# A change to a kernel

A Trainium2 kernel in raw Bass. Each change is traced through the code before it is run; then its result is given, and at the end why.

## The inputs

The reference program's inputs, by name, type and shape:

~~~text
x: float32 [8, 100, 512]
ctx_512: float32 [8, 361, 128]
L0_attn_w_qkv: float32 [1536, 512]
L0_attn_w_swiglu: float32 [4096, 512]
L0_attn_w_out: float32 [512, 2048]
L0_xattn_Wq: float32 [512, 512]
L0_xattn_Wkv_expand: float32 [1024, 128]
L0_xattn_Wout: float32 [512, 512]
L0_ffn_SU_ug: float32 [512]
L0_ffn_SU_dp: float32 [2048]
L0_ffn_Wscale_ug: float32 [4096]
L0_ffn_Wscale_dp: float32 [512]
L0_ffn_W_up: float32 [2048, 512]
L0_ffn_W_gate: float32 [2048, 512]
L0_ffn_W_down: float32 [512, 2048]
L1_attn_wq: float32 [512, 512]
L1_attn_wk: float32 [64, 512]
L1_attn_wv: float32 [64, 512]
L1_attn_wo: float32 [512, 512]
L1_attn_bq: float32 [512]
L1_attn_bk: float32 [64]
L1_attn_bv: float32 [64]
L1_xattn_Wq: float32 [2048, 512]
L1_xattn_w_kc_q: float32 [16, 128, 384]
L1_xattn_w_kc_kv: float32 [16, 128, 128]
L1_xattn_W_qr: float32 [16, 384, 64]
L1_xattn_W_kr: float32 [16, 128, 64]
L1_xattn_Wo: float32 [512, 2048]
L1_ffn_gate_w: float32 [512, 16]
L1_ffn_expert_bias: float32 [16]
L1_ffn_shared_gate_w: float32 [512, 256]
L1_ffn_shared_up_w: float32 [512, 256]
L1_ffn_shared_down_w: float32 [256, 512]
L1_ffn_experts_gate_up: float32 [16, 512, 512]
L1_ffn_experts_down: float32 [16, 256, 512]
L2_attn_W_qkv: float32 [1536, 512]
L2_attn_W_proj: float32 [512, 512]
L2_xattn_Wq: float32 [2048, 512]
L2_xattn_w_kc_q: float32 [16, 128, 384]
L2_xattn_w_kc_kv: float32 [16, 128, 128]
L2_xattn_W_qr: float32 [16, 384, 64]
L2_xattn_W_kr: float32 [16, 128, 64]
L2_xattn_Wo: float32 [512, 2048]
L2_ffn_A: float32 [8, 64, 512]
L2_ffn_B: float32 [8, 512, 64]
L2_ffn_Wr: float32 [8, 512]
L2_ffn_br: float32 [8]
L3_attn_wq: float32 [512, 512]
L3_attn_wk: float32 [512, 512]
L3_attn_wv: float32 [512, 512]
L3_attn_wo: float32 [512, 512]
L3_attn_bern_u: float32 [1, 16]
L3_xattn_Wq: float32 [512, 512]
L3_xattn_Wkv_expand: float32 [1024, 128]
L3_xattn_Wout: float32 [512, 512]
L3_ffn_gate_w: float32 [64, 512]
L3_ffn_gu_w: float32 [64, 256, 512]
L3_ffn_dp_w: float32 [64, 512, 128]
L3_ffn_sh_gate_w: float32 [128, 512]
L3_ffn_sh_up_w: float32 [128, 512]
L3_ffn_sh_down_w: float32 [512, 128]
L3_ffn_sh_gate1_w: float32 [1, 512]
~~~

## The kernel

This version passes the check below. Parts that the changes do not touch are left out, as marked.

~~~python
import numpy as np
import concourse.bass as bass
from concourse import mybir
ALU = mybir.AluOpType
ACT = mybir.ActivationFunctionType
F32 = mybir.dt.float32
U32 = mybir.dt.uint32
AX = mybir.AxisListType
NB, S, L, T, H2 = 8, 100, 361, 800, 400
SLOT, RING = 2048, 6
ARENA = 25600
NEG = -1.0e30
def fm(w):
    o, i = w.shape
    m = min(128, o)
    return w.reshape(o // m, m, i // 128, 128).transpose(3, 0, 2, 1).reshape(128, -1)
def tm(w):
    o, i = w.shape
    return w.T.reshape(i // 128, 128, o).transpose(1, 0, 2).reshape(128, -1)
def col(v):
    return v.reshape(-1, 128).T
def rows(v):
    return np.broadcast_to(v.reshape(1, -1), (128, v.size))
# ... lines 24 to 33 left out
def rope32(pos, div):
# ... lines 35 to 37 left out
    else:
        inv = (np.float32(10000.0) ** (-np.arange(half, dtype=np.float32) / np.float32(half))).astype(np.float32)
    ang = (np.asarray(pos, np.float32)[None, :] * inv[:, None]).astype(np.float32)
    c, s = np.cos(ang), np.sin(ang)
    c = np.tile(np.concatenate([c, c], 0), (4, 1))
    s = np.tile(np.concatenate([-s, s], 0), (4, 1))
    return c.astype(np.float32), s.astype(np.float32)
def rope_mla(n, dim):
    inv = (np.float32(1.0) / np.float32(10000.0) ** (np.arange(0, dim, 2, dtype=np.float32) / np.float32(dim))).astype(np.float32)
    f = (np.arange(n, dtype=np.float32)[:, None] * inv[None, :]).astype(np.float32)
    return np.repeat(np.cos(f), 2, -1).T.astype(np.float32), np.repeat(np.sin(f), 2, -1).T.astype(np.float32)
def shape_constants():
    c = {}
    c["ident"] = np.eye(128, dtype=np.float32)
    c["mean"] = np.full((128, 128), 1.0 / 512, np.float32)
# ... lines 53 to 59 left out
    sg = np.where(np.arange(128) < 64, -1.0, 1.0).astype(np.float32)[:, None]
# ... lines 61 to 63 left out
    partner = (np.arange(384) + 192) % 384
    sign = np.where(partner < 192, -1.0, 1.0).astype(np.float32)[:, None]
    c["cosq"] = co[perm].reshape(3, 128, S).transpose(1, 0, 2).reshape(128, -1)
    c["sinq"] = (si[partner] * sign)[perm].reshape(3, 128, S).transpose(1, 0, 2).reshape(128, -1)
    cm = np.zeros((128, S), np.float32)
    cm[:S] = np.where(np.arange(S)[:, None] >= np.arange(S)[None, :], 0.0, NEG)
    c["causal"] = cm
    e = np.zeros((128, S), np.float32)
    e[S - 1] = 1.0
    c["lastrow"] = e
    c["iota"] = rows(np.arange(64, dtype=np.float32))
    sel = np.zeros((128, 4, 128), np.float32)
    for k in range(4):
        for p in range(128):
            sel[2 * k + p // 64, k, p] = 1.0
    c["sel8"] = sel.reshape(128, -1)
# ... lines 80 to 85 stand in the diff
    b = np.arange(384).reshape(6, 64)
    return np.concatenate([np.concatenate([b[t], b[t + 3]]) for t in range(3)])
PARAMS = {
    "su": (4, lambda i: col(i["L0_ffn_SU_ug"])),
    "sud": (16, lambda i: col(i["L0_ffn_SU_dp"])),
    "wsu": (16, lambda i: col(i["L0_ffn_Wscale_ug"][:2048])),
    "wsg": (16, lambda i: col(i["L0_ffn_Wscale_ug"][2048:])),
    "wsd": (4, lambda i: col(i["L0_ffn_Wscale_dp"])),
    "bq": (4, lambda i: col(i["L1_attn_bq"])),
    "bk": (2, lambda i: col(np.tile(i["L1_attn_bk"].reshape(2, 1, 32), (1, 4, 1)).reshape(-1))),
    "bv": (64, lambda i: rows(i["L1_attn_bv"])),
    "g1w": (64, lambda i: tm(i["L1_ffn_gate_w"].T)),
    "g1b": (16, lambda i: rows(i["L1_ffn_expert_bias"])),
    "wr": (32, lambda i: tm(i["L2_ffn_Wr"])),
    "br": (8, lambda i: rows(i["L2_ffn_br"])),
    "bern": (16, lambda i: rows(i["L3_attn_bern_u"])),
    "g3w": (260, lambda i: tm(np.concatenate([i["L3_ffn_gate_w"], i["L3_ffn_sh_gate1_w"]]))),
}
class Tok:
    def __init__(self, sem, val):
        self.sem, self.val = sem, val
class Eng:
    def __init__(self, name, sem):
        self.name, self.sem, self.n, self.q, self.met = name, sem, 0, [], {}
    def wait(self, *toks):
        for t in toks:
            if t is None:
                continue
            if isinstance(t, (list, tuple)):
                self.wait(*t)
                continue
            if self.met.get(id(t.sem), 0) < t.val:
                self.met[id(t.sem)] = t.val
                self.q.append((t, None, False))
    def do(self, fn, *toks, inc=True):
        self.wait(*toks)
        self.q.append((None, fn, inc))
        if inc:
            self.n += 1
            return Tok(self.sem, self.n)
    def now(self):
        return Tok(self.sem, self.n) if self.n else None
    def flush(self, eng):
        for t, fn, inc in self.q:
            if t is not None:
                eng.wait_ge(t.sem, t.val)
            else:
                i = fn(eng)
                if inc:
                    i.then_inc(self.sem, 1)
class Piece:
    def __init__(self, ap, tok, n, pack):
        self.ap, self.tok, self.n, self.pack, self.rel = ap, tok, n, pack, None
def pipeline(n, *stages):
    for t in range(n + len(stages) - 1):
        for s in range(len(stages) - 1, -1, -1):
            if 0 <= t - s < n:
                stages[s](t - s)
def bc(ap, shape, axis=1):
    return ap.unsqueeze(axis).to_broadcast(shape)
class K:
    def __init__(self, nc, stack, layers):
        self.nc, self.layers = nc, layers
        en = stack.enter_context
        self.sem = lambda name: en(nc.semaphore(name))
        self.pe, self.act, self.dve, self.pool = (Eng(n, self.sem("s_" + n)) for n in ("pe", "act", "dve", "pool"))
        self.sp = Eng("sp", self.sem("s_sp"))
        sb = lambda name, n: en(nc.sbuf_tensor(name, [128, n], F32))
        self.W = sb("W", RING * SLOT)
        self.wsem = [self.sem(f"s_w{i}") for i in range(RING)]
        self.loads = []
        self.consts = shape_constants()
        self.cw = sum(v.shape[1] for v in self.consts.values()) + sum(n for n, _ in PARAMS.values())
        self.C = sb("C", self.cw)
        self.c, at = {}, 0
        for k, v in self.consts.items():
            self.c[k] = self.C[:, at:at + v.shape[1]]
            at += v.shape[1]
        for k, (n, _) in PARAMS.items():
            self.c[k] = self.C[:, at:at + n]
            at += n
        self.X = sb("X", 4 * T)
        self.x = self.X[:, :].rearrange("p (c t) -> p c t", c=4)
        self.CX = sb("CX", T)
        self.KF = sb("KF", NB * L)
        self.KT = sb("KT", NB * 3 * 128)
        self.A = sb("A", ARENA)
        self.small = sb("small", 832)
        self.P = [en(nc.psum_tensor(f"P{i}", [128, 512], F32)) for i in range(8)]
        self.free = [None] * 8
        self.nb = 0
        self.s_in = [self.sem(f"s_in{i}") for i in range(4)]
# ... lines 178 to 183 stand in the diff
        v = self.A[:, at:at + n]
        if len(shape) == 2:
            return v.rearrange("p (a b) -> p a b", a=shape[0])
        if len(shape) == 3:
            return v.rearrange("p (a b c) -> p a b c", a=shape[0], b=shape[1])
        return v
    def load(self, n, pack):
        assert n <= SLOT
        i = len(self.loads)
        s = i % RING
        if i >= RING:
            assert self.loads[i - RING].rel is not None, "the ring's slot is not released"
        p = Piece(self.W[:, s * SLOT:s * SLOT + n], Tok(self.wsem[s], 16 * (i // RING + 1)), n, pack)
        self.loads.append(p)
        return p
    def bank(self):
        b = self.nb % 8
        self.nb += 1
        assert self.free[b] != "busy", b
        self.pe.wait(self.free[b])
        self.free[b] = "busy"
        return b
    def barrier(self):
        es = (self.pe, self.act, self.dve, self.pool)
        now = [e.now() for e in es]
        for e in es:
            e.wait(*now)
    def mm(self, out, lhsT, rhs, start, stop, *toks, inc=False):
        return self.pe.do(lambda e: e.matmul(out, lhsT, rhs, start=start, stop=stop), *toks, inc=inc)
    def tr(self, out, in_, n, *toks, inc=False):
        idn = self.c["ident"][0:n, 0:n]
        return self.pe.do(lambda e: e.transpose(out, in_, idn), *toks, inc=inc)
    def chain(self, out, pairs, *toks):
        self.pe.wait(*toks)
        n = len(pairs)
        for i, (a, b) in enumerate(pairs):
            t = self.mm(out, a, b, i == 0, i == n - 1, inc=i == n - 1)
        return t
    def copy(self, eng, out, in_, *toks):
        if eng is self.act:
            return eng.do(lambda e: e.activation(out, in_, ACT.Copy), *toks)
        return eng.do(lambda e: e.tensor_copy(out, in_), *toks)
    def af(self, out, in_, func, *toks, **kw):
        return self.act.do(lambda e: e.activation(out, in_, func, **kw), *toks)
    def tt(self, out, a, b, op, *toks, eng=None):
        return (eng or self.dve).do(lambda e: e.tensor_tensor(out, a, b, op), *toks)
    def ts(self, out, a, s1, s2, o0, o1, *toks, eng=None):
        if o1 is None:
            return (eng or self.dve).do(lambda e: e.tensor_scalar(out, a, s1, None, o0), *toks)
        return (eng or self.dve).do(lambda e: e.tensor_scalar(out, a, s1, s2, o0, o1), *toks)
    def stt(self, out, a, s, b, o0, o1, *toks):
        return self.dve.do(lambda e: e.scalar_tensor_tensor(out=out, in0=a, scalar=s, in1=b, op0=o0, op1=o1), *toks)
    def rec(self, out, a, *toks):
        return self.dve.do(lambda e: e.reciprocal(out, a), *toks)
    def red(self, out, a, op, *toks, negate=None):
        return self.dve.do(lambda e: e.tensor_reduce(out, a, AX.X, op, negate=negate), *toks)
    def hs(self, h):
        return slice(H2 * h, H2 * h + H2)
    def rstd(self, src, sq, r, eps, h, *toks):
        hs = self.hs(h)
# ... lines 244 to 247 left out
        self.free[b] = t
# ... lines 249 to 258 left out
    def project(self, w, rhs, rt, kc, ms, evac, wt=None):
# ... lines 260 to 265 left out
    def full(self, name, sel, src, rt, evac, nm=4):
# ... lines 267 to 276 left out
    def l0_attn(self):
        self.barrier()
        x = self.x
        SQ, R, XN = self.ar(0, 4, T), self.ar(3200, T), self.ar(4000, 4, T)
# ... lines 281 to 287 left out
        done = {}
# ... lines 289 to 294 left out
        self.barrier()
# ... lines 296 to 316 left out
        G = self.ar(23200, 2, H2)
        self.barrier()
# ... lines 319 to 321 left out
        for g in range(8):
# ... lines 323 to 325 left out
            for m in range(2):
                for h in range(2):
                    hs = self.hs(h)
                    bu, bg = self.bank(), self.bank()
                    tu = self.chain(self.P[bu][:, 0:H2], [(w[:, m, k, :], Q[:, k, hs]) for k in range(4)], yt[h], p.tok)
                    tg = self.chain(self.P[bg][:, 0:H2], [(w[:, 2 + m, k, :], Q[:, k, hs]) for k in range(4)])
# ... lines 332 to 337 left out
        Z, zt = self.ar(4000, 4, T), [None, None]
# ... lines 339 to 346 left out
    def heads32(self, name, qt, kt, V, vt, nk, mask, at, out, group, special=None):
        scale = float(np.float32(1.0) / np.sqrt(np.float32(32)))
        E = [self.ar(at + 1600 * i, 16, S) for i in range(2)]
# ... lines 350 to 352 left out
        st = {}
# ... lines 354 to 377 left out
        def turn(b):
            e, pt = E[b % 2], PT[b % 2]
            for g in range(4):
                k = self.bank()
                ps = self.P[k][0:nk, 0:4 * S].rearrange("p (a b) -> p a b", a=4)
                for j in range(4):
                    t = self.tr(ps[:, j, :], e[0:S, 4 * g + j, 0:nk], S, st["e", b], inc=j == 3)
                st["pt", b] = t
                t = self.copy(self.act if g % 2 else self.dve, pt[0:nk, 4 * g:4 * g + 4, :], ps, t, st.get(("pv", b - 2)))
                self.free[k] = t
                st["c", b, g] = t
# ... lines 389 to 420 left out
    def values_tm(self, V, w, wt, src, heads, rt, bias=None, nk=S):
        ones = self.dve.do(lambda e: e.memset(V[0:nk, :, :, 32], 1.0))
# ... lines 423 to 437 left out
    def xattn(self, pre):
        self.barrier()
        Q, Kk, V = self.ar(0, 4, T), self.ar(3200, 4, T), self.ar(6400, NB, 16 * 33)
        V = V.rearrange("p b (h d) -> p b h d", h=16)
# ... lines 442 to 457 left out
        p.rel = self.pe.now()
        self.full(pre + "Wq", lambda w: w, self.x, self.xt, eq)
        self.pe.wait(qd[-1], kd[-1])
# ... lines 461 to 464 left out
    def out_proj(self, name, OT, ot):
        Z, zt = self.ar(0, 4, T), [None, None]
        self.dve.wait(self.pe.now())
        self.full(name, lambda w: w, OT, ot, self.add_residual(Z, zt))
        self.act.wait(self.pe.now())
        self.layernorm(Z, self.ar(3200, 4, T), self.ar(6400, T), zt)
    def rope(self, src, n, cos, sin, tmp, st, width):
        out = []
        for m in range(n):
            for h in range(2):
# ... lines 475 to 481 left out
                t1 = self.tt(tm4, p4, bc(sin, [128, 4, S]), ALU.mult, t)
                self.free[b] = t1
                t2 = self.tt(s4, s4, bc(cos, [128, 4, S]), ALU.mult, t)
# ... lines 485 to 487 left out
    def l1_attn(self):
        self.barrier()
        pre = "L1_attn_"
        Q, Kk, V = self.ar(0, 4, T), self.ar(3200, 2, T), self.ar(6400, NB, 66)
        V = V.rearrange("p b (h d) -> p b h d", h=2)
        p = self.load(1280, lambda i: np.concatenate(
            [fm(np.tile(i[pre + "wk"].reshape(2, 1, 32, 512), (1, 4, 1, 1)).reshape(256, 512)), tm(i[pre + "wv"])], 1))
# ... lines 495 to 506 left out
        p.rel = self.pe.now()
# ... lines 508 to 511 left out
        self.pe.wait(t)
# ... lines 513 to 516 left out
    def l2_attn(self):
        self.barrier()
        pre = "L2_attn_"
        Q, Kk, V = self.ar(0, 4, T), self.ar(3200, 4, T), self.ar(6400, NB, 16 * 33)
        V = V.rearrange("p b (h d) -> p b h d", h=16)
        dst, done = [Q, Kk], []
# ... lines 523 to 530 left out
        p.rel = self.pe.now()
        self.pe.wait(done[-1])
# ... lines 533 to 536 left out
    def l3_attn(self):
        self.barrier()
        pre = "L3_attn_"
        SB, NK = 10, 60
        Q, Kk, V = self.ar(0, 4, T), self.ar(3200, 4, T), self.ar(6400, NB, 16 * 33)
        V = V.rearrange("p b (h d) -> p b h d", h=16)
        dst, done = [Q, Kk], {}
# ... lines 544 to 557 left out
        p.rel = self.pe.now()
# ... lines 559 to 562 left out
        KS = self.ar(10624, 4, NB * NK).rearrange("p c (b k) -> p c b k", b=NB)
        ks = Kk.rearrange("p c (b s) -> p c b s", b=NB)
        for c in range(4):
            self.copy(self.dve, KS[:, c, :, 0:SB], ks[:, c, :, 0:SB], t)
            t2 = self.copy(self.dve, KS[:, c, :, SB:NK], ks[:, c, :, 50:S], t)
        self.pe.wait(t2)
# ... lines 569 to 590 left out
    def prep(self):
        CF = self.ar(0, NB, L)
# ... lines 593 to 595 left out
        self.pe.wait(self.ic)
        last = {}
        for b in range(NB):
            k = self.bank()
            t = self.mm(self.P[k][:, 0:L], self.c["swap128"], CF[:, b, :], True, True, self.ik2, inc=True)
            t1 = self.tt(tmp[:, b % 2, :], self.P[k][:, 0:L], self.c["sink"], ALU.mult, t)
            self.free[k] = t1
            t2 = self.tt(kf[:, b, :], CF[:, b, :], self.c["cosk"], ALU.mult, t)
# ... lines 604 to 611 left out
    def mla(self, pre, roped):
        self.barrier()
# ... lines 614 to 616 left out
        Z = self.ar(0, 4, T)
# ... lines 618 to 622 left out
        MH = self.ar(15936, 2, 128)
# ... lines 624 to 626 left out
        sm = self.small
        perm = q384() if roped else np.arange(384)
        part = (perm + 192) % 384
        zt = [None, None]
        for hg in range(4):
# ... lines 632 to 634 left out
            self.barrier()
            for hh in range(4):
# ... lines 637 to 666 left out
                if not roped:
# ... lines 668 to 670 left out
                    tm_ = self.copy(self.dve, MH[:, h % 2, :], self.P[k][:, 0:128], t)
# ... lines 672 to 700 left out
            self.barrier()
            st = {}
# ... lines 703 to 715 left out
            def turn(b):
                pm = Pm[:, b % 2, :].rearrange("p (a l) -> p a l", a=4)
                pt = PT[:, b % 2, :].rearrange("p (j c) -> p j c", j=3)
                for j in range(3):
                    n = min(128, L - 128 * j)
                    k = self.bank()
                    for hh in range(4):
                        t = self.tr(self.P[k][0:n, S * hh:S * hh + S], pm[0:S, hh, 128 * j:128 * j + n], S, st["p", b], inc=hh == 3)
                    st["pt", b] = t
                    t = self.copy(self.act if j == 1 else self.dve, pt[0:n, j, :], self.P[k][0:n, 0:H2], t, st.get(("pv", b - 2)))
                    self.free[k] = t
                    st["c", b, j] = t
# ... lines 728 to 751 left out
            base = x if hg == 0 else Z
# ... lines 753 to 756 left out
        self.barrier()
        self.layernorm(Z, self.ar(3200, 4, T), self.ar(6400, T), zt)
    def l0_ffn(self):
        self.barrier()
# ... lines 761 to 763 left out
        XH = self.ar(20992, 4, T)
# ... lines 765 to 776 left out
        src, dst = B1, B2
        t = bt[-2:]
        for lev in range(4):
            s = 1 << lev
            for base in range(0, 16, 2 * s):
                a, b_ = src[:, base:base + s, :], src[:, base + s:base + 2 * s, :]
                self.tt(dst[:, base:base + s, :], a, b_, ALU.add, t)
                t1 = self.tt(dst[:, base + s:base + 2 * s, :], a, b_, ALU.subtract)
            t = t1
            src, dst = dst, src
# ... lines 787 to 799 left out
        sm = self.small
        ws = self.ts(sm[:, 0:16], self.c["wsu"], 1.0, None, ALU.mult, None)
        ws = self.tt(sm[:, 0:16], sm[:, 0:16], self.c["sud"], ALU.mult, ws)
        wd = self.ts(sm[:, 16:20], self.c["wsd"], float(np.float32(1.0) / np.sqrt(np.float32(2048))), None, ALU.mult, None)
        self.barrier()
        G = sm[:, 32:832].rearrange("p (a t) -> p a t", a=2)
        ht, gfree, n = [None, None], [None, None], 0
        for g in range(8):
            p = self.load(2048, lambda i, g=g: np.concatenate(
                [fm(i["L0_ffn_W_up"][256 * g:256 * g + 256]), fm(i["L0_ffn_W_gate"][256 * g:256 * g + 256])], 1))
            w = p.ap.rearrange("p (m k c) -> p m k c", m=4, k=4)
            for m in range(2):
                f = 2 * g + m
                for h in range(2):
                    hs = self.hs(h)
                    bu, bg = self.bank(), self.bank()
                    tu = self.chain(self.P[bu][:, 0:H2], [(w[:, m, k, :], XH[:, k, hs]) for k in range(4)], xh[h], p.tok)
                    tg = self.chain(self.P[bg][:, 0:H2], [(w[:, 2 + m, k, :], XH[:, k, hs]) for k in range(4)])
                    t = self.af(G[:, n % 2, :], self.P[bg][:, 0:H2], ACT.Silu, tg, gfree[n % 2], scale=self.c["wsg"][:, f:f + 1])
                    self.free[bg] = t
                    t = self.stt(H[:, f, hs], self.P[bu][:, 0:H2], sm[:, f:f + 1], G[:, n % 2, :], ALU.mult, ALU.mult, tu, t, ws)
                    self.free[bu] = gfree[n % 2] = ht[h] = t
                    n += 1
            p.rel = self.pe.now()
        self.dve.wait(self.pe.now())
        Z, zt = XH, [None, None]
        def evacz(m, h, ps, t):
            zt[h] = self.stt(Z[:, m, self.hs(h)], ps, sm[:, 16 + m:17 + m], x[:, m, self.hs(h)], ALU.mult, ALU.add, t, wd)
            return zt[h]
        self.project(lambda m, k: B1[:, k, 128 * m:128 * m + 128], lambda k, h: H[:, k, self.hs(h)],
                     [[ht[0], wdt], [ht[1], wdt]], 16, range(4), evacz)
        self.act.wait(self.pe.now())
        self.dve.wait(self.pe.now())
        self.layernorm(Z, self.ar(8192, 4, T), self.ar(12000, T), zt)
    def router(self, w, n, bias, sm, width):
        t = None
        for b in range(NB):
            k = self.bank()
            t = self.chain(self.P[k][0:S, 0:n], [(self.x[:, c, S * b:S * b + S], w[:, c, :]) for c in range(4)], self.xt[b // 4])
            if bias is None:
                t = self.copy(self.dve, sm[0:S, b, 0:n], self.P[k][0:S, 0:n], t)
            else:
                t = self.tt(sm[0:S, b, 0:n], self.P[k][0:S, 0:n], bias[0:S, :], ALU.add, t)
            self.free[k] = t
        return t
    def top(self, vals, b, n, mx, ix, ixf, *toks):
        v, m, i, f = vals[0:S, b, 0:n], mx[0:S, b, :], ix[0:S, b, :], ixf[0:S, b, :]
# ... lines 847 to 912 stand in the diff
        pre = "L1_ffn_"
        E = 16
        SC, CB, OH = self.ar(0, NB, E), self.ar(128, NB, E + 1), self.ar(300, NB, E)
        BI = self.ar(500, NB, E)
        MX, IX, IF = self.ar(700, NB, 8), self.ar(800, NB, 8).bitcast(U32), self.ar(900, NB, 8)
        SS = self.ar(1000, NB)
        w = self.c["g1w"].rearrange("p (k e) -> p k e", k=4)
        t = self.router(w, E, None, SC, E)
        t = self.af(SC[0:S], SC[0:S], ACT.Sigmoid, t)
        t = self.tt(BI[0:S], SC[0:S], bc(self.c["g1b"][0:S, :], [S, NB, E]), ALU.add, t)
        for b in range(NB):
            t = self.top(BI, b, E, MX, IX, IF, t)
# ... lines 925 to 948 stand in the diff
        E = 64
        LG, CB, WK = self.ar(0, NB, E + 1), self.ar(600, NB, E + 1), self.ar(1200, NB, E)
        MX, NM, SS = self.ar(1800, NB, 8), self.ar(1900, NB), self.ar(1950, NB)
        w = self.c["g3w"].rearrange("p (k e) -> p k e", k=4)
        t = self.router(w, E + 1, None, LG, E + 1)
        tl = t
        for b in range(NB):
            lg = LG[0:S, b, 0:E]
# ... lines 957 to 978 stand in the diff
        LG, PR, OH = self.ar(0, NB, E), self.ar(64, NB, E), self.ar(128, NB, E)
        MX, IX, IF = self.ar(192, NB, 8), self.ar(256, NB, 8).bitcast(U32), self.ar(320, NB, 8)
        NM, SS = self.ar(384, NB), self.ar(392, NB)
        GT = self.ar(400, T)
        GB = self.ar(1200, 4, T)
        Hh = self.ar(4400, 4, T)
        w = self.c["wr"].rearrange("p (k e) -> p k e", k=4)
        t = self.router(w, E, self.c["br"], LG, E)
        t = self.red(NM[0:S], LG[0:S], ALU.max, t)
        t = self.tt(LG[0:S], LG[0:S], bc(NM[0:S], [S, NB, E], 2), ALU.subtract, t)
        t = self.af(PR[0:S], LG[0:S], ACT.Exp, t)
        t = self.red(SS[0:S], PR[0:S], ALU.add, t)
        t = self.rec(SS[0:S], SS[0:S], t)
        t = self.tt(PR[0:S], PR[0:S], bc(SS[0:S], [S, NB, E], 2), ALU.mult, t)
        for b in range(NB):
            t = self.top(PR, b, E, MX, IX, IF, t)
        t = self.tt(OH[0:S], bc(self.c["iota"][0:S, 0:E], [S, NB, E]), IF[0:S, :, 0:1].to_broadcast([S, NB, E]), ALU.is_equal, t)
        t = self.tt(OH[0:S], OH[0:S], MX[0:S, :, 0:1].to_broadcast([S, NB, E]), ALU.mult, t)
        t = self.ts(OH[0:S], OH[0:S], 1.0 / 64, None, ALU.mult, None, t)
        gt = [None, None]
        for b in range(NB):
            k = self.bank()
            t1 = self.tr(self.P[k][0:E, 0:S], OH[0:S, b, :], S, t, inc=True)
            gt[b // 4] = self.copy(self.act, GT[0:E, S * b:S * b + S], self.P[k][0:E, 0:S], t1)
            self.free[k] = gt[b // 4]
        gb = {}
        sel = self.c["sel8"].rearrange("p (k c) -> p k c", k=4)
        for m in range(4):
            for h in range(2):
                k = self.bank()
                t1 = self.mm(self.P[k][:, 0:H2], sel[0:E, m, :], GT[0:E, self.hs(h)], True, True, gt[h], inc=True)
                gb[m, h] = self.copy(self.act, GB[:, m, self.hs(h)], self.P[k][:, 0:H2], t1)
                self.free[k] = gb[m, h]
        ht = [None, None]
        def evac(m, h, ps, t):
            ht[h] = self.tt(Hh[:, m, self.hs(h)], ps, GB[:, m, self.hs(h)], ALU.mult, t, gb[m, h])
            return ht[h]
        self.full("L2_ffn_A", lambda a: a.reshape(512, 512), self.x, self.xt, evac)
        Z, zt = self.ar(7600, 4, T), [None, None]
        self.full("L2_ffn_B", lambda a: a.transpose(1, 0, 2).reshape(512, 512), Hh, ht, self.add_residual(Z, zt))
        self.layernorm(Z, self.ar(10800, 4, T), self.ar(14000, T), zt)
# ... lines 1020 to 1030 left out
def build(nc, layers=range(12)):
    from contextlib import ExitStack
    with ExitStack() as stack:
        k = K(nc, stack, layers)
        k.act.wait(k.ic)
        k.dve.wait(k.ic)
        k.prep()
        for n in layers:
            k.layer(n)
        total = sum(128 * p.n for p in k.loads)
        wd = nc.dram_tensor("weights", [total], F32, kind="ExternalInput").ap()
        cd = nc.dram_tensor("constants", [128, k.cw], F32, kind="ExternalInput").ap()
        xd = nc.dram_tensor("xt", [128, 4 * T], F32, kind="ExternalInput").ap()
        kd = nc.dram_tensor("ctx", [128, NB * L], F32, kind="ExternalInput").ap()
        od = nc.dram_tensor("out", [128, 4 * T], F32, kind="ExternalOutput").ap()
        block = stack.enter_context(nc.Block())
        @block.sync
        def _(e):
            e.dma_start(k.C[:, :], cd).then_inc(k.s_in[0], 16)
            e.dma_start(k.A[:, 0:NB * L], kd).then_inc(k.s_in[3], 16)
            e.dma_start(k.X[:, :], xd).then_inc(k.s_in[1], 16)
            e.dma_start(k.CX[:, :].rearrange("p (b s) -> p b s", b=NB),
                        kd.rearrange("p (b l) -> p b l", b=NB)[:, :, 0:S]).then_inc(k.s_in[2], 16)
            at = 0
            sp = Eng("sp", None)
            for i, p in enumerate(k.loads):
                if i >= RING:
                    sp.wait(k.loads[i - RING].rel)
                src = wd[at:at + 128 * p.n].rearrange("(p n) -> p n", n=p.n)
                at += 128 * p.n
                sem = p.tok.sem
                sp.q.append((None, lambda e, p=p, src=src, sem=sem: e.dma_start(p.ap, src).then_inc(sem, 16), False))
            sp.flush(e)
            for t in k.xt:
                e.wait_ge(t.sem, t.val)
            e.dma_start(od, k.X[:, :]).then_inc(k.s_out, 16)
            e.wait_ge(k.s_out, 16)
        @block.tensor
        def _(e):
            k.pe.flush(e)
        @block.scalar
        def _(e):
            k.act.flush(e)
# ... lines 1074 to 1080 stand in the diff
    cx = np.asarray(inputs["ctx_512"]).transpose(2, 0, 1).reshape(128, NB * L)
    cc = np.concatenate([v for v in k.consts.values()] + [f(inputs) for _, f in PARAMS.values()], 1)
    parts = [np.ascontiguousarray(p.pack(inputs)) for p in k.loads]
    for p, a in zip(k.loads, parts):
# ... lines 1085 to 1091 stand in the diff
    from concourse.bass_utils import run_bass_kernel_spmd as _run
    nc = _bacc.Bacc("TRN2", target_bir_lowering=False, num_devices=1)
    k = build(nc)
    r = _run(nc, [pack(k, inputs)], core_ids=[0])
    o = r.results[0]["out"]
    return _np.ascontiguousarray(o.reshape(128, 4, NB, S).transpose(2, 3, 1, 0).reshape(NB, S, 512))
~~~

## The check

Each version is built for the chip and then run in the instruction-level simulator with its race detector on. The run must end, and the outputs must be finite and agree with the reference within bounds. A version can fail by a data race, a semaphore race, a deadlock, NaN or inf, wrong values, a read of memory that it has not written, or a refusal by the build. The simulator fills memory that was never written with NaN and refuses most reads of bytes that still belong to an earlier tile.

## Change 1, to the kernel above

~~~diff
--- before.py
+++ after.py
@@ -80,6 +80,12 @@
     m = np.ones((128, H2), np.float32)
     m[:, ::S] = 0.0
     c["restart"] = m
+    c["tri"] = np.zeros((128, 64), np.float32)
+    c["tri"][:64] = np.triu(np.ones((64, 64), np.float32), 1)
+    c["thr"] = rows(128.0 * np.arange(7, dtype=np.float32))
+    c["tiles"] = rows(np.arange(113, dtype=np.float32))
+    c["lane"] = np.arange(128, dtype=np.float32)[:, None]
+    c["token"] = np.arange(128, dtype=np.float32)[:, None] + 100 * np.arange(8, dtype=np.float32)[None, :]
     c["eps"] = rows(np.array([1.1920929e-07, 1e-05, 0.0, 1.0], np.float32))
     return c
 def q384():
@@ -178,6 +184,16 @@
         self.s_out = self.sem("s_out")
         self.ic, self.ix, self.ik, self.ik2 = (Tok(s, 16) for s in self.s_in)
         self.xt = [self.ix, self.ix]
+        self.gsem = [self.sem(f"s_g{i}") for i in range(16)]
+        self.ssem = [self.sem(f"s_s{i}") for i in range(4)]
+        self.s_list = [self.sem(f"s_l{i}") for i in range(2)]
+        self.ng = self.ns = self.nl = 0
+        dram = lambda name, shape, dt, kind: nc.dram_tensor(name, shape, dt, kind=kind).ap()
+        self.XD = dram("x_by_token", [T, 512], F32, "Internal")
+        self.TD = dram("slot_tokens", [113 * 128, 1], U32, "Internal")
+        self.YD = dram("slot_outputs", [113 * 128, 512], F32, "Internal")
+        self.E1 = dram("experts1", [16 * 128, 3072], F32, "ExternalInput")
+        self.E3 = dram("experts3", [64 * 128, 1536], F32, "ExternalInput")
     def ar(self, at, *shape):
         n = int(np.prod(shape))
         assert at + n <= ARENA, (at, n)
@@ -847,66 +863,204 @@
         t = self.dve.do(lambda e: e.max(m, v), *toks)
         t = self.dve.do(lambda e: e.max_index(i, m, v), t)
         return self.dve.do(lambda e: e.tensor_copy(f, i), t)
-    def experts(self, ne, nf, load_gu, load_d, gate, at):
+    def shared(self, nf, load, gate, ACC, G, HI):
         x = self.x
-        ACC = self.ar(at, NB, 512)
-        G = self.ar(at + 4096, 2, nf * T)
-        HI = self.ar(at + 4096 + 2 * nf * T, 2, nf * T)
+        p, q = load()
+        w = p.ap[:, 0:1024 * nf].rearrange("p (m k c) -> p m k c", m=2 * nf, k=4)
+        wd = (q.ap if q else p.ap[:, 1024:1536]).rearrange("p (f n) -> p f n", f=nf)
+        for f in range(nf):
+            for h in range(2):
+                hs = self.hs(h)
+                bg, bu = self.bank(), self.bank()
+                tg = self.chain(self.P[bg][:, 0:H2], [(w[:, f, k, :], x[:, k, hs]) for k in range(4)], p.tok, self.xt[h])
+                tu = self.chain(self.P[bu][:, 0:H2], [(w[:, nf + f, k, :], x[:, k, hs]) for k in range(4)])
+                t = self.af(G[:, f, hs], self.P[bg][:, 0:H2], ACT.Silu, tg)
+                self.free[bg] = t
+                t = self.tt(HI[:, f, hs], self.P[bu][:, 0:H2], G[:, f, hs], ALU.mult, tu, t)
+                self.free[bu] = t
+        acc = {}
+        for b in range(NB):
+            k = self.bank()
+            t1 = self.chain(self.P[k][0:S, :], [(HI[:, f, S * b:S * b + S], wd[:, f, :]) for f in range(nf)], t,
+                            q.tok if q else None)
+            self.free[k] = acc[b] = gate(ACC[0:S, b, :], self.P[k][0:S, :], b, t1)
+        p.rel = self.pe.now()
+        if q:
+            q.rel = p.rel
+        return acc
+    def gather(self, out, table, idx, *toks):
+        sem = self.gsem[self.ng % len(self.gsem)]
+        self.ng += 1
+        val = 16 * ((self.ng - 1) // len(self.gsem) + 1)
+        self.pool.wait(*toks)
+        if val > 16:
+            self.pool.wait(Tok(sem, val - 16))
+        self.pool.q.append((None, lambda e: e.indirect_dma_start(
+            out, None, table, bass.IndirectOffsetOnAxis(ap=idx, axis=0)).then_inc(sem, 16), False))
+        return Tok(sem, val)
+    def scatter(self, table, idx, src, *toks):
+        sem = self.gsem[self.ng % len(self.gsem)]
+        self.ng += 1
+        val = 16 * ((self.ng - 1) // len(self.gsem) + 1)
+        self.pool.wait(*toks)
+        if val > 16:
+            self.pool.wait(Tok(sem, val - 16))
+        self.pool.q.append((None, lambda e: e.indirect_dma_start(
+            table, bass.IndirectOffsetOnAxis(ap=idx, axis=0), src, None).then_inc(sem, 16), False))
+        return Tok(sem, val)
+    def store(self, out, in_, *toks):
+        sem = self.ssem[self.ns % len(self.ssem)]
+        self.ns += 1
+        val = 16 * ((self.ns - 1) // len(self.ssem) + 1)
+        self.act.wait(*toks)
+        if val > 16:
+            self.act.wait(Tok(sem, val - 16))
+        self.act.q.append((None, lambda e: e.dma_start(out, in_).then_inc(sem, 16), False))
+        return Tok(sem, val)
+    def sparse(self, E, kk, nf, MK, CB, mt, ct, wd, shared):
+        NT = (T * kk + 127 * E) // 128
+        x = self.x
+        ACC = self.ar(8000, NB, 512)
+        XT = self.ar(12096, NB, 512)
+        nw = 1536 * nf
+        R = 4 // nf
+        WT = self.ar(12096, R, nw)
+        XG = self.ar(18240, 4, 512)
+        XF = self.ar(20288, 2, 512)
+        G, HI = self.ar(21312, 2, 256), self.ar(21824, 2, 256)
+        Y = self.ar(22336, 3, 512)
+        XD, TD, YD = self.XD, self.TD, self.YD
+        U = lambda a: a.bitcast(U32)
+        sx = []
+        for b in range(NB):
+            k = self.bank()
+            for c in range(4):
+                t = self.tr(self.P[k][0:S, 128 * c:128 * c + 128], x[:, c, S * b:S * b + S], 128, self.xt[b // 4], inc=c == 3)
+            t = self.copy(self.act, XT[0:S, b, :], self.P[k][0:S, :], t)
+            self.free[k] = t
+            sx.append(self.store(XD[S * b:S * b + S, :], XT[0:S, b, :], t))
+        MT, RK = self.ar(4000, T), self.ar(4800, T)
+        sm = self.small
+        for g in range(2):
+            k = self.bank()
+            for b in range(4):
+                t = self.tr(self.P[k][0:E, S * b:S * b + S], MK[0:S, 4 * g + b, :], S, mt, inc=b == 3)
+            t = self.copy(self.dve, MT[0:E, self.hs(g)], self.P[k][0:E, 0:H2], t)
+            self.free[k] = t
+        t = self.dve.do(lambda e: e.tensor_tensor_scan(RK[0:E, :], MT[0:E, :], MT[0:E, :], 0.0, ALU.add, ALU.max), t)
+        cmp7, tl, base, end = sm[0:E, 0:7], sm[0:E, 8:9], sm[0:E, 9:10], sm[0:E, 10:11]
+        t = self.ts(cmp7, self.c["thr"][0:E, :], RK[0:E, T - 1:T], None, ALU.is_lt, None, t)
+        t = self.red(tl, cmp7, ALU.add, t)
+        k = self.bank()
+        t = self.mm(self.P[k][0:E, 0:1], self.c["tri"][0:E, 0:E], tl, True, True, t, inc=True)
+        t1 = self.ts(base, self.P[k][0:E, 0:1], 128.0, None, ALU.mult, None, t)
+        t2 = self.tt(end, self.P[k][0:E, 0:1], tl, ALU.add, t)
+        self.free[k] = t2
+        t = self.stt(RK[0:E, :], RK[0:E, :], base, MT[0:E, :], ALU.add, ALU.mult, t1, t2)
+        CM = self.ar(5600, 113)
+        tc = self.ts(CM[0:E, 0:NT], self.c["tiles"][0:E, 0:NT], end, None, ALU.is_ge, None, t)
+        SLT = self.ar(6400, NB, E)
+        g_ = 512 // E
+        ts_ = t
+        for g in range(0, NB, min(g_, NB)):
+            n = min(g_, NB)
+            k = self.bank()
+            for b in range(n):
+                t = self.tr(self.P[k][0:S, E * b:E * b + E], RK[0:E, S * (g + b):S * (g + b) + S], E, ts_, inc=b == n - 1)
+            t = self.copy(self.dve, SLT[0:S, g:g + n, :], self.P[k][0:S, 0:E * n].rearrange("p (b e) -> p b e", b=n), t)
+            self.free[k] = t
+        SV, SI = self.ar(5720, NB, 8), U(self.ar(5784, NB, 8))
+        TK = U(self.ar(5850, NB))
+        for b in range(NB):
+            t = self.dve.do(lambda e, b=b: e.max(SV[0:S, b, :], SLT[0:S, b, :]), t)
+        SF = self.ar(5860, NB, 8)
+        t = self.ts(SF[0:S, :, 0:kk], SV[0:S, :, 0:kk], -1.0, None, ALU.add, None, t)
+        t = self.dve.do(lambda e: e.tensor_copy(SI[0:S, :, 0:kk], SF[0:S, :, 0:kk]), t)
+        t = self.dve.do(lambda e: e.tensor_copy(TK[0:S, :], self.c["token"][0:S, :]), t)
+        ZR = U(self.ar(6924, 128))
+        tz = self.dve.do(lambda e: e.memset(ZR[:, :], 0))
+        tz = self.store(TD[0:128 * NT, :].rearrange("(t r) o -> t (r o)", r=128), ZR[0:NT, :], tz)
+        sc = [self.scatter(TD[:, :], SI[0:S, b, j:j + 1], TK[0:S, b:b + 1], t, tz) for b in range(NB) for j in range(kk)]
+        k = self.bank()
+        t = self.mm(self.P[k][:, 0:NT], self.c["mean"][0:E, :], CM[0:E, 0:NT], True, True, tc, inc=True)
+        WF, WI = self.ar(7060, NT), U(self.ar(7180, NT))
+        t = self.ts(WF, self.P[k][:, 0:NT], 512.0, float(E - 1), ALU.mult, ALU.min, t)
+        self.free[k] = t
+        t = self.ts(WF, WF, 128.0, self.c["lane"], ALU.mult, ALU.add, t)
+        wi = self.dve.do(lambda e: e.tensor_copy(WI[:, :], WF[:, :]), t)
+        GP, EQ = self.ar(7300, NB, 8), self.ar(3400, NB, E)
+        t = ct
+        for j in range(kk):
+            t = self.tt(EQ[0:S], SLT[0:S], SV[0:S, :, j:j + 1].to_broadcast([S, NB, E]), ALU.is_equal, t)
+            t = self.tt(EQ[0:S], EQ[0:S], CB[0:S, :, 0:E], ALU.mult, t)
+            t = self.red(GP[0:S, :, j], EQ[0:S], ALU.add, t)
+        gp = t
+        acc = shared(ACC, self.ar(18240, nf, T), self.ar(18240 + nf * T, nf, T))
+        TU, TF, TI = U(self.ar(7370, 128)), self.ar(7500, 128), U(self.ar(7630, NT))
+        sem = self.s_list[self.nl]
+        self.nl += 1
+        self.act.wait(sc)
+        self.act.q.append((None, lambda e: e.dma_start(
+            TU[0:NT, :], TD[0:128 * NT, :].rearrange("(t r) o -> t (r o)", r=128)).then_inc(sem, 16), False))
+        t = self.dve.do(lambda e: e.tensor_copy(TF[0:NT, :], TU[0:NT, :]), Tok(sem, 16))
+        k = self.bank()
+        t = self.tr(self.P[k][:, 0:NT], TF[0:NT, :], NT, t, inc=True)
+        ti = self.dve.do(lambda e: e.tensor_copy(TI[:, :], self.P[k][:, 0:NT]), t)
+        self.free[k] = ti
+        over = [self.pe.now(), self.dve.now(), self.act.now()]
         st = {}
-        def up(e):
-            p = load_gu(e)
-            w = p.ap.rearrange("p (m k c) -> p m k c", m=2 * nf, k=4) if nf == 2 else \
-                p.ap[:, 0:1024].rearrange("p (m k c) -> p m k c", m=2, k=4)
-            g, hi = (a[:, e % 2, :].rearrange("p (f t) -> p f t", f=nf) for a in (G, HI))
-            for f in range(nf):
-                for h in range(2):
-                    hs = self.hs(h)
-                    bg, bu = self.bank(), self.bank()
-                    tg = self.chain(self.P[bg][:, 0:H2], [(w[:, f, k, :], x[:, k, hs]) for k in range(4)], p.tok)
-                    tu = self.chain(self.P[bu][:, 0:H2], [(w[:, nf + f, k, :], x[:, k, hs]) for k in range(4)])
-                    t = self.af(g[:, f, hs], self.P[bg][:, 0:H2], ACT.Silu, tg, st.get(("h", e - 2)))
-                    self.free[bg] = t
-                    t = self.tt(hi[:, f, hs], self.P[bu][:, 0:H2], g[:, f, hs], ALU.mult, tu, t, st.get(("d", e - 2)))
-                    self.free[bu] = t
-            st["h", e] = t
-            if nf == 2:
-                p.rel = self.pe.now()
-            else:
-                st["p", e] = p
-        def down(e):
-            hi = HI[:, e % 2, :].rearrange("p (f t) -> p f t", f=nf)
-            if nf == 2:
-                p = load_d(e)
-                w = p.ap.rearrange("p (f n) -> p f n", f=2)
-                wt = p.tok
-            else:
-                p = st["p", e]
-                w = p.ap[:, 1024:1536].rearrange("p (f n) -> p f n", f=1)
-                wt = None
-            for b in range(NB):
-                k = self.bank()
-                t = self.chain(self.P[k][0:S, :], [(hi[:, f, S * b:S * b + S], w[:, f, :]) for f in range(nf)], st["h", e], wt)
-                st["d", e] = t
+        def fetch(i):
+            st["w", i] = self.gather(WT[:, i % R, :], wd, WI[:, i:i + 1], wi, sx, over, st.get(("d", i - R)))
+            st["x", i] = self.gather(XG[:, i % 4, :], XD[:, :], TI[:, i:i + 1], ti, sx, over, st.get(("t", i - 4)))
+        def turn(i):
+            k = self.bank()
+            for c in range(4):
+                t = self.tr(self.P[k][:, 128 * c:128 * c + 128], XG[:, i % 4, 128 * c:128 * c + 128], 128, st["x", i], inc=c == 3)
+            st["t", i] = t
+            t = self.copy(self.dve, XF[:, i % 2, :], self.P[k][:, :], t, st.get(("u", i - 2)))
+            self.free[k] = t
+            st["f", i] = t
+        def up(i):
+            w = WT[:, i % R, 0:1024 * nf].rearrange("p (m k c) -> p m k c", m=2 * nf, k=4)
+            xf = XF[:, i % 2, :].rearrange("p (c t) -> p c t", c=4)
+            k = self.bank()
+            for m in range(2 * nf):
+                t = self.chain(self.P[k][:, 128 * m:128 * m + 128], [(w[:, m, c, :], xf[:, c, :]) for c in range(4)],
+                               st["f", i], st["w", i])
+            st["u", i] = t
+            n = 128 * nf
+            t = self.af(G[:, i % 2, 0:n], self.P[k][:, 0:n], ACT.Silu, t, st.get(("h", i - 2)))
+            t = self.tt(HI[:, i % 2, 0:n], self.P[k][:, n:2 * n], G[:, i % 2, 0:n], ALU.mult, t, st.get(("d", i - 2)))
+            self.free[k] = t
+            st["h", i] = t
+        def down(i):
+            w = WT[:, i % R, 1024 * nf:1536 * nf].rearrange("p (f n) -> p f n", f=nf)
+            k = self.bank()
+            t = self.chain(self.P[k][:, :], [(HI[:, i % 2, 128 * f:128 * f + 128], w[:, f, :]) for f in range(nf)], st["h", i])
+            st["d", i] = t
+            t = self.copy(self.act, Y[:, i % 3, :], self.P[k][:, :], t, st.get(("s", i - 3)))
+            self.free[k] = t
+            st["s", i] = self.store(YD[128 * i:128 * i + 128, :], Y[:, i % 3, :], t)
+        pipeline(NT, fetch, lambda i: None, lambda i: None, turn, up, down)
+        done = [st["s", i] for i in range(NT - min(NT, len(self.ssem)), NT)]
+        YG = self.ar(12096, 8, 512)
+        pe = self.pe.now()
+        Z, zt = self.ar(18240, 4, T), [None, None]
+        n = 0
+        for b in range(NB):
+            for j in range(kk):
+                t = self.gather(YG[0:S, n % 8, :], YD[:, :], SI[0:S, b, j:j + 1], done, pe, st.get(("y", n - 8)))
                 a = ACC[0:S, b, :]
-                if e == 0:
-                    t = self.ts(a, self.P[k][0:S, :], gate(b, e), None, ALU.mult, None, t)
-                else:
-                    t = self.stt(a, self.P[k][0:S, :], gate(b, e), a, ALU.mult, ALU.add, t, st["acc", b])
-                st["acc", b] = t
-                self.free[k] = t
-            p.rel = self.pe.now()
-        pipeline(ne, up, down)
-        Z, zt = self.ar(at + 4096, 4, T), [None, None]
-        self.dve.wait(self.pe.now())
-        for b in range(NB):
+                acc[b] = self.stt(a, YG[0:S, n % 8, :], GP[0:S, b, j:j + 1], a, ALU.mult, ALU.add, t, gp, acc[b])
+                st["y", n] = acc[b]
+                n += 1
             k = self.bank()
             ps = self.P[k][:, 0:4 * S].rearrange("p (c s) -> p c s", c=4)
             for c in range(4):
-                t = self.tr(ps[:, c, :], ACC[0:S, b, 128 * c:128 * c + 128], S, st["acc", b], inc=c == 3)
+                t = self.tr(ps[:, c, :], ACC[0:S, b, 128 * c:128 * c + 128], S, acc[b], inc=c == 3)
             sl = slice(S * b, S * b + S)
-            zt[b // 4] = self.tt(Z[:, :, sl], ps, x[:, :, sl], ALU.add, t)
+            zt[b // 4] = self.tt(Z[:, :, sl], ps, x[:, :, sl], ALU.add, t, done)
             self.free[k] = zt[b // 4]
-        self.barrier()
         self.layernorm(Z, self.ar(0, 4, T), self.ar(3200, T), zt)
     def l1_ffn(self):
         self.barrier()
@@ -925,24 +1079,16 @@
         iota = bc(self.c["iota"][0:S, 0:E], [S, NB, E])
         t = self.tt(CB[0:S, :, 0:E], iota, IF[0:S, :, 0:1].to_broadcast([S, NB, E]), ALU.is_equal, t)
         t = self.tt(OH[0:S], iota, IF[0:S, :, 1:2].to_broadcast([S, NB, E]), ALU.is_equal, t)
-        t = self.tt(CB[0:S, :, 0:E], CB[0:S, :, 0:E], OH[0:S], ALU.add, t)
-        t = self.tt(CB[0:S, :, 0:E], CB[0:S, :, 0:E], SC[0:S], ALU.mult, t)
+        t = tm_ = self.tt(OH[0:S], CB[0:S, :, 0:E], OH[0:S], ALU.add, t)
+        t = self.tt(CB[0:S, :, 0:E], OH[0:S], SC[0:S], ALU.mult, t)
         t = self.red(SS[0:S], CB[0:S, :, 0:E], ALU.add, t)
         t = self.ts(SS[0:S], SS[0:S], 1e-20, None, ALU.add, None, t)
         t = self.rec(SS[0:S], SS[0:S], t)
         t = self.tt(CB[0:S, :, 0:E], CB[0:S, :, 0:E], bc(SS[0:S], [S, NB, E], 2), ALU.mult, t)
-        t = self.dve.do(lambda e: e.memset(CB[0:S, :, E:E + 1], 1.0), t)
-        def gu(e):
-            if e == E:
-                return self.load(2048, lambda i: np.concatenate([fm(i[pre + "shared_gate_w"].T), fm(i[pre + "shared_up_w"].T)], 1))
-            return self.load(2048, lambda i: fm(i[pre + "experts_gate_up"][e].T))
-        def dn(e):
-            if e == E:
-                return self.load(1024, lambda i: tm(i[pre + "shared_down_w"].T))
-            return self.load(1024, lambda i: tm(i[pre + "experts_down"][e].T))
-        self.dve.wait(t)
-        self.pe.wait(*self.xt)
-        self.experts(E + 1, 2, gu, dn, lambda b, e: CB[0:S, b, e:e + 1], 4400)
+        self.sparse(E, 2, 2, OH, CB, tm_, t, self.E1, lambda ACC, G, HI: self.shared(2, lambda: (
+            self.load(2048, lambda i: np.concatenate([fm(i[pre + "shared_gate_w"].T), fm(i[pre + "shared_up_w"].T)], 1)),
+            self.load(1024, lambda i: tm(i[pre + "shared_down_w"].T))), lambda a, ps, b, t: self.copy(self.act, a, ps, t),
+            ACC, G, HI))
     def l3_ffn(self):
         self.barrier()
         pre = "L3_ffn_"
@@ -957,22 +1103,18 @@
             t = self.dve.do(lambda e, b=b, lg=lg: e.max(MX[0:S, b, :], lg), t)
             t = self.dve.do(lambda e, b=b, lg=lg: e.match_replace(WK[0:S, b, :], MX[0:S, b, :], lg, -3.0e38), t)
         cb = CB[0:S, :, 0:E]
-        t = self.tt(cb, WK[0:S], LG[0:S, :, 0:E], ALU.not_equal, t)
+        MK = self.ar(2000, NB, E)
+        t = mt = self.tt(MK[0:S], WK[0:S], LG[0:S, :, 0:E], ALU.not_equal, t)
         t = self.tt(WK[0:S], LG[0:S, :, 0:E], bc(MX[0:S, :, 0], [S, NB, E], 2), ALU.subtract, t)
         t = self.af(WK[0:S], WK[0:S], ACT.Exp, t)
-        t = self.tt(cb, cb, WK[0:S], ALU.mult, t)
+        t = self.tt(cb, MK[0:S], WK[0:S], ALU.mult, t)
         t = self.red(SS[0:S], cb, ALU.add, t)
         t = self.rec(SS[0:S], SS[0:S], t)
         t = self.tt(cb, cb, bc(SS[0:S], [S, NB, E], 2), ALU.mult, t)
         t2 = self.af(CB[0:S, :, E:E + 1], LG[0:S, :, E:E + 1], ACT.Sigmoid, tl)
-        def gu(e):
-            if e == E:
-                return self.load(1536, lambda i: np.concatenate(
-                    [fm(i[pre + "sh_gate_w"]), fm(i[pre + "sh_up_w"]), i[pre + "sh_down_w"].T], 1))
-            return self.load(1536, lambda i: np.concatenate([fm(i[pre + "gu_w"][e]), i[pre + "dp_w"][e].T], 1))
-        self.dve.wait(t, t2)
-        self.pe.wait(*self.xt)
-        self.experts(E + 1, 1, gu, None, lambda b, e: CB[0:S, b, e:e + 1], 4400)
+        self.sparse(E, 8, 1, MK, CB, mt, t, self.E3, lambda ACC, G, HI: self.shared(1, lambda: (self.load(1536, lambda i: np.concatenate(
+            [fm(i[pre + "sh_gate_w"]), fm(i[pre + "sh_up_w"]), i[pre + "sh_down_w"].T], 1)), None),
+            lambda a, ps, b, t: self.ts(a, ps, CB[0:S, b, E:E + 1], None, ALU.mult, None, t, t2), ACC, G, HI))
     def l2_ffn(self):
         self.barrier()
         E = 8
@@ -1074,7 +1216,18 @@
         @block.vector
         def _(e):
             k.dve.flush(e)
+        @block.gpsimd
+        def _(e):
+            k.pool.flush(e)
     return k
+def experts1(i):
+    g = np.asarray(i["L1_ffn_experts_gate_up"]).reshape(16, 4, 128, 4, 128).transpose(0, 2, 3, 1, 4).reshape(16 * 128, 2048)
+    d = np.asarray(i["L1_ffn_experts_down"]).reshape(16, 2, 128, 512).transpose(0, 2, 1, 3).reshape(16 * 128, 1024)
+    return np.concatenate([g, d], 1)
+def experts3(i):
+    g = np.asarray(i["L3_ffn_gu_w"]).reshape(64, 2, 128, 4, 128).transpose(0, 4, 1, 3, 2).reshape(64 * 128, 1024)
+    d = np.asarray(i["L3_ffn_dp_w"]).transpose(0, 2, 1).reshape(64 * 128, 512)
+    return np.concatenate([g, d], 1)
 def pack(k, inputs):
     x = np.asarray(inputs["x"])
     xt = x.reshape(T, 4, 128).transpose(2, 1, 0).reshape(128, 4 * T)
@@ -1085,7 +1238,7 @@
         assert a.shape == (128, p.n), (a.shape, p.n)
     ws = np.concatenate([a.reshape(-1) for a in parts])
     return {"xt": np.ascontiguousarray(xt), "ctx": np.ascontiguousarray(cx), "constants": np.ascontiguousarray(cc),
-            "weights": ws}
+            "weights": ws, "experts1": experts1(inputs), "experts3": experts3(inputs)}
 def kernel(**inputs):
     import numpy as _np
     import concourse.bacc as _bacc
~~~

### Trace

1. Hunks in order.
 - Constants: `tri` 64, `thr` 7, `tiles` 113, `lane` 1 and `token` 8 columns, 193 floats more in `C`.
 - `__init__`: 16 `gsem`, 4 `ssem`, 2 `s_list`; DRAM `XD`, `TD`, `YD`, `E1`, `E3`.
 - `experts` removed; `shared`, `gather`, `scatter`, `store`, `sparse` added, over arena columns 3400 to 23872.
 - `l1_ffn`, `l3_ffn`: the mask goes to its own buffer (`OH`, `MK`) and `sparse` is called.
 - Block: a `gpsimd` body flushes `k.pool`.
 - Packing: `experts1`, `experts3` and two new inputs.

2. Space. 193 floats are 772 bytes per partition. Constants at lines 53 to 63 are left out, so the total cannot be formed. Growth is small.

3. Arena map. `ACC` is 8000..12096, `XT` 12096..16192. `WT` is `R * nw`: for `nf=2`, R=2 and nw=3072; for `nf=1`, R=4 and nw=1536; both end at 18240. `XG` ends at 20288, `XF` 21312, `G` 21824, `HI` 22336, `Y` 23872, below 25600. Small tables: `CM` to 5713, `SV` 5720, `SI` 5784, `TK` 5850, `SF` to 5924, `SLT` 6400..6912 at E=64, `ZR` to 7052, `WI` to 7293, `GP` to 7364, `TI` to 7743. `EQ` at 3400..3912 clears `MK` (2000..2512). `XT` and `WT` overlap, and `fetch` passes `sx`, the stores that read `XT`. No overlap is left open there.

4. Routing arithmetic. Is the tile count enough? L1: (1600 + 2032)//128 = 28; L3: (6400 + 8128)//128 = 113. These bound the sum of rounded-up expert tiles. `thr` 0..768 compared `is_lt` with a count gives its ceiling by 128, at most 7 for 800 tokens. The scan computes max(mask + state, mask), a running count. `tri` is strictly upper, so the matmul with it as lhsT gives the exclusive prefix; `base` is 128 times that, `end` adds `tl`. `RK` becomes a 1-based slot where the mask is one, otherwise 0. `CM` summed through `mean` (1/512) and multiplied by 512 counts the experts finished before a tile, which is the tile's expert. Values stay below 2^24, exact in fp32.

5. Scatter and list. `SI` is slot minus one, `TK` the token number; both are complete when `t` (the `TK` copy, later on the same semaphore) is met. `tz` orders the zero fill of `TD` before the scatters. Each scatter takes the next `gsem` and waits for that semaphore's former value: L3's 64 scatters reach 64 on each of 16 semaphores, one increment in flight per semaphore. That matches the Trainium skill's DMA page, which asks for one semaphore per in-flight transfer. `self.act.wait(sc)` precedes the read into `TU`. The destination rows are distinct by construction. Unfilled slots hold token 0, a valid row of `XD`. The list is closed by these waits.

6. Packing. `experts1` reshapes [e,k,p,m,c] to [e,p,m,k,c], as the `fm` of the transposed matrix gave; its down part matches `tm`. `experts3` gives [e,p,m,k,c] from [e,m,c,k,p]. The columns 0:1024nf and 1024nf:1536nf agree with `up` and `down`.

7. `shared`. G and HI at 18240 onward lie over `XG` and `XF`; `over` is taken after `shared` and passed to each `fetch`. `q.tok` guards the down weights, and `p.rel`, `q.rel` are set after the last chain. It holds.

8. The pipeline: does every ring slot wait for its last reader? The call is `pipeline(NT, fetch, lambda i: None, lambda i: None, turn, up, down)`, six stages. `for s in range(len(stages) - 1, -1, -1)` at time t runs down(t-5), up(t-4), turn(t-3), then fetch(t).
 - `XG`, four slots: fetch(i) asks `st.get(("t", i - 4))`. At t=i, turn(i-3) has just been traced, so entry i-4 exists. At i=4 it is turn(0), traced at t=3. This ring is guarded.
 - `WT`, R slots: fetch(i) asks `st.get(("d", i - R))`. At t=i the newest down is i-5. For R=2 the key is i-2, not written until t=i+3. For R=4 the key is i-4, written at t=i+1. In both cases `st.get` returns None.

9. What does None do? `Eng.wait` has `if t is None: continue`, so the wait is dropped silently. First trips in L1, R=2:
 - t=0: fetch(0) gathers weights into `WT[:, 0, :]`.
 - t=1: fetch(1) into slot 1.
 - t=2: fetch(2) into slot 0 with tokens `wi, sx, over` and None. Those were already met by Pool, so it issues at once. up(0) is traced only at t=4, down(0) at t=5.
 - t=3: fetch(3) into slot 1; t=4: fetch(4) into slot 0 again.
 Middle trip i=10: its key `("d", 8)` does not exist; the newest down is 5. Last trip i=27: the key is 25, the newest down is 22.

10. Could another wait order them by accident? The semaphore reuse in `gather` waits for the gather 16 back, that is eight fetches earlier, which concerns only other gathers. The `XG` gather of fetch(i-1) made Pool wait for turn(i-5), the transpose of an older tile. turn(i-5) precedes up(i-5) on PE, but nothing in that wait reaches up(i-2) or down(i-2). For fetch(2) even that token is absent. On the reader's side, up(0) waits `st["w", 0]`, fetch(0)'s gather only; it never waits for fetch(2). So PE's read of `WT[:, 0, :]` in up(0) and down(0) and fetch(2)'s write to the same bytes have no order. Also fetch(0) and fetch(2) are two DMAs writing the same bytes with no semaphore between them, and the DMA page gives no order to DMAs on one queue. The suspicion becomes a finding.

11. Effect on values: on a likely schedule fetch(2) lands before up(0) runs, since nothing holds Pool back, so tile 0 uses tile 2's weights. The values would be wrong too where the experts differ, but the unordered accesses are met as soon as those gathers run.

12. Remaining rings: `XF` has two slots and waits `("u", i-2)`: turn(i) runs at t=i+3, when up(i-1) has been traced, so it exists. `G` waits `("h", i-2)`, `HI` `("d", i-2)`: up(i) at t=i+4 follows down(i-1). `Y` waits `("s", i-3)`, present. `done` covers the last four stores on four distinct semaphores, each chained to its earlier values, so `YD` is complete before the final gathers. `YG` overlies `WT` and `pe` covers its readers. `YG` reuse waits `("y", n-8)`, set in order.

13. PSUM in `up`: four accumulation groups, one after another, in disjoint 128-column parts of a bank. The PSUM page says a first matmul clears bits, not data, so finished groups keep their sums. ACT reads, then DVE after ACT's token, so no bank collision.

14. Weighing. No build refusal or deadlock shows in the printed lines: all semaphore waits are on work traced earlier. The `WT` ring is unguarded on every schedule, already at the third fetch of the L1 expert layer, and again with R=4 in L3. Forecast: the race detector reports the gather into `WT` against another gather or the matmuls reading that slot; wrong values would come behind it.

Verdict before the run: it fails with a data race (chance of passing: 4 in 100).

### Result

The version failed with a data race.

~~~text
PsumBankConflict: PSUM bank conflict (core 0): DVE READ(P3) and the earlier Activation READ(P3) both use PSUM bank 3, partitions 0-31, and nothing orders them: the earlier instruction is Activation instruction #499 and engine DVE is only synchronized with Activation instructions through #495.
Prior Instruction I-12445 : ACT Activation wait:S[s_pe]>=932 out=[dt.float32@A_set+10048:[[25600, 100], [1, 512]]] in=[dt.float32@P3_set:[[512, 100], [1, 512]], 0, 1, 0] func=ActivationFunctionType.Copy  update:S[s_act]++1
Current Instruction I-16731 : DVE TensorCopy wait:S[s_pe]>=936 out=[dt.uint32@A_set+7630:[[25600, 128], [1, 28]]] in=[dt.float32@P3_set:[[512, 128], [1, 28]]]  update:S[s_dve]++1
~~~

## Trying a fix

The DVE TensorCopy writes `A_set+7630`, which is `TI`. Its lambda reads `self.P[k]` only at flush, after `sparse` has rebound `k`. The Activation copy writes 10048, so `b` is 4 in `shared`, on P3; the next bank, for the transpose into `TI`, is P7. The 84 banks of the pipeline and eight of the final loop move `k` 92 places on, to P3. The line `ti = self.dve.do(lambda` set this off. The bank must be bound when traced; `self.copy` does that through its arguments. The other printed lambdas of `sparse` use names not rebound, or `b=b`. Steps 8 to 10 hold as a second, hidden fault: the `WT` gather asks for a `down` not yet traced. It can be traced later, in `turn`.

~~~diff
--- before.py
+++ after.py
@@ -1006,12 +1006,12 @@
         k = self.bank()
         t = self.tr(self.P[k][:, 0:NT], TF[0:NT, :], NT, t, inc=True)
-        ti = self.dve.do(lambda e: e.tensor_copy(TI[:, :], self.P[k][:, 0:NT]), t)
+        ti = self.copy(self.dve, TI[:, :], self.P[k][:, 0:NT], t)
         self.free[k] = ti
         over = [self.pe.now(), self.dve.now(), self.act.now()]
         st = {}
         def fetch(i):
-            st["w", i] = self.gather(WT[:, i % R, :], wd, WI[:, i:i + 1], wi, sx, over, st.get(("d", i - R)))
             st["x", i] = self.gather(XG[:, i % 4, :], XD[:, :], TI[:, i:i + 1], ti, sx, over, st.get(("t", i - 4)))
         def turn(i):
+            st["w", i] = self.gather(WT[:, i % R, :], wd, WI[:, i:i + 1], wi, sx, over, st.get(("d", i - R)))
             k = self.bank()
             for c in range(4):
~~~

The `TI` copy now reads the bank its transpose filled. At pipeline time i+3, `down(i-2)` is traced before `turn(i)`, so the weight gather finds its token for R=2 and R=4, and `up(i)` follows at i+4. No space or semaphore is added, and every Pool wait is on work traced earlier, so no deadlock is expected. The untested tail remains the risk: indirect gathers, the reuse of `YG` and `Z`, and left-out code. Chance of passing: 77 in 100.

The patched version passed the check.

The last run confirms that the patched version passes; it was not run on a chip. Both faults are cured by the code, but no run tested the `WT` hunk alone. The patch shortens the prefetch of the weights: each weight gather is now traced one trip before its `up`, not four. With R=4 that is later than needed, since `down(i-4)` is traced at i+1, so a stage of its own there would also serve.

## Why change 1 failed

A lambda passed to `do` reads its captured names at `flush`, while the waits and `self.free[k]` are fixed when the line is traced; Python's late binding makes the two disagree once `k` is rebound. In the printed lines of the version before the change, the PSUM operands went through helpers such as `copy`, `tt`, `mm` and `tr`, which take them as arguments.

The ring has a second rule: `st.get` supplies a wait only if the slot's last reader is already traced, because `wait` skips None. Earlier, `pipeline(ne, up, down)` traced `down(e - 2)` before `up(e)`, and `load` asserted the release of its slot.

A chip would be harmed (not run): the indices would come from the wrong bank, by the code, and the Trainium skill's PSUM page says ScalarE and VectorE reads in one bank and quadrant at the same time raise `PSUM_COLLISION`.

The trace in hindsight. The verdict, a data race, was right. It rested on another fault than the one reported: steps 8 to 10 decided it on the `WT` ring, and no step examined the `TI` copy's lambda.

- Step 14, "the race detector reports the gather into `WT`": it reported the `TI` copy against the b=4 `shared` copy, both on P3.
- Step 5, "L3's 64 scatters reach 64 on each of 16 semaphores": `ng` carries over. L1 makes 16 + 56 + 16 = 88 gathers and scatters, so after L3's scatters these semaphores stand at 160 or 144.
- Step 10, "which concerns only other gathers": `gather` and `scatter` share `gsem`, so for the first eight fetches of each expert layer the transfer 16 back is a scatter. The step's conclusion does not change.
- Step 13, "four accumulation groups": `for m in range(2 * nf)` makes four in L1 and two in L3. The step's conclusion does not change.
- Step 1, "over arena columns 3400 to 23872": the `layernorm` call at the end of `sparse` also uses columns 0 to 4000.

The `WT` fault stands on the code; no message tests it. The patched version lacks it: the weight gather is traced in `turn`, where `("d", i - R)` is present for every reused slot.

To carry over. When a change queues lambdas that run later, check every name they capture: one rebound afterwards in the same function, such as a bank index, makes the instruction use another bank than the one its waits guard.
